# Cross-attention layer and decoder layer with MLP, pipelined over sixteen batches

A Trainium2 kernel in raw Bass, and a series of changes to it. Each change is traced through the code, then its result is given.

Every engine's queue walks the same list `body.steps`, in which up to five batches are in flight at once, and acts on the step kinds it dispatches. TensorE makes projections and scores in PSUM; VectorE's `extremes` moves masked, negated scores into one of three `prob` slots, ScalarE takes the exponentials, GpSimd's `normalize` scales them, and VectorE's `turn_blocks` transposes 32x32 blocks into `blocks`. The sync queue's `exchange` then moves `blocks` into `prob_b`, so that keys lie on partitions for the matmuls of `weigh`. Residual sums and statistics are made in `res` and `mv` on VectorE, `rstd` on GpSimd, and `layer_norm` normalizes `res` in place on VectorE. Semaphores counted per batch (`count(b, per, n)`) or per place order all of this.

## The inputs

The reference program's inputs, by name, type and shape:

~~~text
x: float32 [16, 256, 256]
ctx_1024: float32 [16, 256, 256]
mask_BxSxS2_bf0: bool [16, 256, 256]
mask_SxS_ik1: int32 [256, 256]
L0_xattn_Wq: float32 [256, 1024]
L0_xattn_bq: float32 [1024]
L0_xattn_Wk: float32 [256, 1024]
L0_xattn_bk: float32 [1024]
L0_xattn_Wv: float32 [256, 1024]
L0_xattn_bv: float32 [1024]
L0_xattn_Wo: float32 [1024, 256]
L0_xattn_bo: float32 [256]
L0_xattn_gamma: float32 [256]
L0_xattn_beta: float32 [256]
L1_xattn_q_w: float32 [256, 256]
L1_xattn_q_b: float32 [256]
L1_xattn_k_w: float32 [256, 256]
L1_xattn_k_b: float32 [256]
L1_xattn_v_w: float32 [256, 256]
L1_xattn_v_b: float32 [256]
L1_xattn_o_w: float32 [256, 256]
L1_xattn_o_b: float32 [256]
L1_xattn_cq_w: float32 [256, 256]
L1_xattn_cq_b: float32 [256]
L1_xattn_ck_w: float32 [256, 256]
L1_xattn_ck_b: float32 [256]
L1_xattn_cv_w: float32 [256, 256]
L1_xattn_cv_b: float32 [256]
L1_xattn_co_w: float32 [256, 256]
L1_xattn_co_b: float32 [256]
L1_xattn_lin1_w: float32 [256, 1024]
L1_xattn_lin1_b: float32 [1024]
L1_xattn_lin2_w: float32 [1024, 256]
L1_xattn_lin2_b: float32 [256]
L1_xattn_ln1_g: float32 [256]
L1_xattn_ln1_b: float32 [256]
L1_xattn_ln2_g: float32 [256]
L1_xattn_ln2_b: float32 [256]
L1_xattn_ln3_g: float32 [256]
L1_xattn_ln3_b: float32 [256]
~~~

## The kernel

This version passes the check below. Parts that the changes do not touch are left out, as marked.

~~~python
from contextlib import ExitStack
import numpy as np
import concourse.bass as bass
from concourse import mybir
ALU = mybir.AluOpType
ACT = mybir.ActivationFunctionType
AXIS = mybir.AxisListType
F32 = mybir.dt.float32
F32R = mybir.dt.float32r
BF16 = mybir.dt.bfloat16
I32 = mybir.dt.int32
U8 = mybir.dt.uint8
P = 128
BATCH, TOK, D = 16, 256, 256
TT, DT = TOK // P, D // P
HEADS = 16
PAIRS, QUADS = HEADS // 2, HEADS // 4
DH0, DH1 = 64, D // HEADS
INNER = HEADS * DH0
FF = 1024
SLOT = 32
HALF = 64
EPS = 1e-5
BIG = 2.0 ** 127
SCALE = {"A": DH0 ** -0.5, "B": DH1 ** -0.5, "C": DH1 ** -0.5}
P_RING, B_RING, T_RING = 3, 2, 4
LAG, BLOCKS = 3, 2
DVE_JOBS = {"q": 4, "kc": 1, "wo": 1,
            "qs": 1, "ks": 1, "vs": 1, "os": 1, "qc": 1, "oc": 1, "hd": 1, "y": 1}
ACT_JOBS = {"k": 4, "v": 4, "vc": 1, "x1T": 1, "x2T": 1, "x3T": 1, "h": 3}
STREAM = {**dict.fromkeys(("columns", "mask_in"), "x"),
# ... lines 32 to 35 left out
LN_STEPS = {"ln0": 1, "ln1": 1, "ln2": 1, "ln3": 3}
NEXT = {"a": "b", "b": "c", "c": "m"}
LAST = {"a": 1, "b": 2, "b2": 1, "c": 3, "c2": 2, "c3": 1, "m": 4, "m2": 3, "m3": 2, "m4": 1}
HOME = {"c3": "B"}
class Line:
    def __init__(self, steps, carried):
        self.steps = steps
        self.pairs = {g - len(carried): p[1:] for g, p in enumerate(carried)}
        self.places = 0
    def score(self, *pair):
        self.pairs[self.places] = pair
        self.steps.append(("S",) + pair)
# ... lines 48 to 64 left out
    def step(kind, name, i=0, stream=None):
        return kind, name, i, stream or STREAM[name]
# ... lines 67 to 73 left out
    def here(items):
        return [x for x in items if x[3] in present]
# ... lines 76 to 207 left out
class Body:
    def __init__(self, batches, before=None, base=None):
# ... lines 210 to 221 left out
        self.end = self.base[0] + len(self.pairs), self.base[1] + len(self.banks)
    def batch(self, step):
        return self.batches[step[3]]
    def place(self, step):
        _, name, p, stream = step
        if ("S", name, p, stream) in self.pairs:
            return self.base[0] + self.pairs.index(("S", name, p, stream))
        return self.base[0] - len(self.before.pairs) + self.before.pairs.index(("S", name, p, STREAM[name]))
    def quad(self, step):
        return self.place(step) // 2
    def pair_at(self, place):
        i = place - self.base[0]
        body = self if i >= 0 else self.before
        pair = body.pairs[i]
        return pair, body.batch(pair)
    def slot(self, step, ring):
        return self.place(step) % ring
    def earlier(self, step, back, same):
# ... lines 240 to 251 left out
def program(nc, io):
    with ExitStack() as ctx:
        def sb(name, shape, dt=F32):
            return ctx.enter_context(nc.sbuf_tensor(name, shape, dt))
        def sem(name):
            return ctx.enter_context(nc.semaphore(name))
# ... lines 258 to 299 left out
        bank = lambda n: ctx.enter_context(nc.psum_tensor(n, [P, 512], F32))
# ... lines 301 to 319 left out
        SAVES, PARTS, SPREADS = 4, 4, 8
# ... lines 321 to 337 left out
        k_parts = nc.dram_tensor("k_parts", (BATCH, 2, PARTS, DH1, PAIRS, TOK), F32)
        v_kept = nc.dram_tensor("v_kept", (BATCH, P, TT, D), F32)
# ... lines 340 to 348 left out
        sorted_bias = {n: nc.dram_tensor("bias_" + n, (DT, P), F32) for n in ("q", "k", "cq", "ck")}
        L0, L1 = "L0_xattn_", "L1_xattn_"
        def count(b, per, n):
            return b * per + n
        def jobs_of(name):
            return DVE_JOBS.get(name) or ACT_JOBS[name]
        def bank_of(body, step):
            return ps_g[(body.base[1] + body.banks.index(("J",) + step[1:])) % 3]
        LN_AFTER = {"wo": "ln0", "os": "ln1", "oc": "ln2", "y": "ln3"}
        LN_ROWS = {"ln0": ("g0", "b0"), "ln1": ("g1", "b1"), "ln2": ("g2", "b2"), "ln3": ("g3", "b3")}
        BIAS1 = {"qs": "q", "qc": "cq", "ks": "k", "kc": "ck"}
        def place(p):
            return 4 * (p // 4) + 2 * (p % 2) + (p // 2) % 2
        def score_bank(body, step, i):
            return ps_s[(2 * body.place(step) + i) % 4]
        def bodies():
            body = None
            for n in range(4):
                body = Body(dict(zip("xabcm", range(n, -1, -1))), body)
                yield body
            for n in range(4, BATCH):
                body = Body(dict(zip("xabcm", range(n, -1, -1))), body)
                yield body
            yield Body({s: BATCH - n for s, n in LAST.items()}, body)
        block = ctx.enter_context(nc.Block())
        @block.sync
        def _(sp):
            def load_mask(body, step):
                b = body.batch(step)
                if "a" not in body.present:
                    return
                sp.wait_ge(mask_read, count(b - 1, 1, 1))
                sp.dma_start(mask_u8[:, :, :].unsqueeze(1), m_d[:, bass.ds(b, 1)]).then_inc(m_in, 16)
            def load_residual(body, step):
                b = body.batch(step)
                sp.wait_ge(taken["x1T"], count(b - 1, 1, 1))
                sp.wait_ge(res_ready["ln1"], count(b - 1, 2, 2))
                sp.dma_start(res["ln0"][:, :, :].unsqueeze(1), x_d[:, bass.ds(b, 1)]).then_inc(x_in, 16)
            def load_columns(body, step):
                b = body.batch(step)
                if "a" not in body.present:
                    return
                sp.wait_ge(filled["q"], count(b - 1, 4, 4))
                sp.dma_start(x_t[:, :, :].unsqueeze(1), x_cols[:, bass.ds(b, 1)]).then_inc(x_cols_in, 16)
                for n in ("k", "v", "kc", "vc"):
                    sp.wait_ge(filled[n], count(b - 1, jobs_of(n), jobs_of(n)))
                sp.dma_start(c_t[:, :, :].unsqueeze(1), c_cols[:, bass.ds(b, 1)]).then_inc(c_cols_in, 16)
            def store(body, step):
                b = body.batch(step)
                sp.wait_ge(ln_out["ln3"], count(b, 3, 3))
                sp.dma_start(o_d[:, bass.ds(b, 1)], res["ln3"][:, :, :].unsqueeze(1)).then_inc(out_done, 16)
            def save_cross(body, step):
                b = body.batch(step)
                sp.wait_ge(taken["kc"], count(b, 1, 1))
                for part in range(PARTS):
                    sp.dma_start(k_parts[bass.ds(b, 1), :, part].rearrange("b e r c t -> (r c) b e t"),
                                 k_hl[:, part % 2].unsqueeze(1)).then_inc(k_saved, 16)
                sp.wait_ge(taken["vc"], count(b, 1, 1))
                sp.dma_start(v_kept[bass.ds(b, 1)].rearrange("b p t d -> p b t d"),
                             v_next[:, :, :].unsqueeze(1)).then_inc(v_saved, 16)
            def load_values(body, step):
                b = body.batch(step)
                sp.wait_ge(v_saved, count(b, 16, 16))
                home = HOME.get(step[3], "C")
                if home == "B":
                    sp.wait_ge(weighed["B"], count(b, QUADS, QUADS))
                elif not (isinstance(b, int) and b == 0):
                    sp.wait_ge(weighed["C"], count(b - 1, QUADS, QUADS))
                sp.dma_start(v1[home][:, :, :].unsqueeze(1),
                             v_kept[bass.ds(b, 1)].rearrange("b p t d -> p b t d")).then_inc(v_loaded, 16)
            def home_free(s, b, home):
                if s != home:
                    sp.wait_ge(scored["B"], count(b, HEADS, HEADS))
                elif not (isinstance(b, int) and b == 0):
                    sp.wait_ge(scored[s], count(b - 1, HEADS, HEADS))
            def spread_keys(b):
                sp.wait_ge(taken["ks"], count(b, 1, 1))
                home_free("B", b, "B")
                for part in range(PARTS):
                    for e in range(2):
                        row = HALF * e + DH1 * part
                        sp.dma_start(k4["B"][row:row + DH1, e].bitcast(F32), k_hl[:, part % 2, e]
                                     ).then_inc(spread_k["B"], 16)
            def load_keys(b, home):
                sp.wait_ge(k_saved, count(b, 16 * SAVES, 16 * SAVES))
                home_free("C", b, home)
                for e in range(2):
                    sp.dma_start(k4[home][HALF * e:HALF * (e + 1), e].bitcast(F32),
                                 k_parts[bass.ds(b, 1)].rearrange("b e a r c t -> e (b a r) c t")[e]
                                 ).then_inc(spread_k["C"], 16)
            def spread_queries(s, b, home):
                parts = q_hl if s == "B" else k_hl
                home_free(s, b, home)
                for part in range(PARTS):
                    if part % 2 == 0:
                        sp.wait_ge((q_high[s], taken["qs" if s == "B" else "qc"])[part // 2], count(b, 1, 1))
                    for e in range(2):
                        row = HALF * e + DH1 * part
                        sp.dma_start(q4[home][row:row + DH1].bitcast(F32), parts[:, part // 2, e]
                                     ).then_inc(spread_q[s], 16)
            def exchange(body, step):
                n = body.place(step)
                sp.wait_ge(flipped, n + 1)
                if n >= T_RING:
                    (_, s0, p0, _), b0 = body.pair_at(n - T_RING)
                    sp.wait_ge(weighed[s0], count(b0, QUADS, p0 // 2 + 1))
                for q in range(4):
                    sp.dma_start(prob_b[:, n % T_RING, q, :], blocks[q * SLOT:(q + 1) * SLOT, n % B_RING]
                                 ).then_inc(landed[n % T_RING], 16)
            sp.dma_start(x_t[:, :, :], x_cols[:, 0]).then_inc(x_cols_in, 16)
            sp.dma_start(c_t[:, :, :], c_cols[:, 0]).then_inc(c_cols_in, 16)
            for i in range(4):
# ... lines 461 to 465 left out
                if i == 0:
                    sp.dma_start(res["ln0"][:, :, :], x_d[:, 0]).then_inc(x_in, 16)
                    sp.dma_start(row["bo0"][:, :], io[L0 + "bo"].partition_broadcast(P)).then_inc(w_in["bo0"], 16)
            sp.dma_start(h_t[:, 0:TT, :].bitcast(I32), io["mask_SxS_ik1"].rearrange("(t p) k -> p t k", p=P)
                         ).then_inc(w_in["mask"], 16)
# ... lines 471 to 476 left out
            for n in w1:
# ... lines 478 to 481 left out
                else:
                    sp.dma_start(unsorted.get(n, w1[n])[:, :, :], wide(f"{L1}{n}_w")).then_inc(w_in["attn1"], 16)
            for n, src in (("g0", L0 + "gamma"), ("b0", L0 + "beta"), ("g1", L1 + "ln1_g"),
                           ("b1", L1 + "ln1_b"), ("g2", L1 + "ln2_g"), ("b2", L1 + "ln2_b")):
                sp.dma_start(col[n][:, :], column(src), allow_slow_non_contiguous=True
                             ).then_inc(w_in["small"], 16)
            sp.dma_start(col["l1"][:, :], column(L1 + "lin1_b"), allow_slow_non_contiguous=True
# ... lines 489 to 493 left out
            for n in ("v", "cv"):
                by_rows = io[f"{L1}{n}_b"].rearrange("(e g q) -> e q g", e=2, q=HALF)
                for e in range(2):
                    sp.dma_start(col[n][HALF * e:HALF * (e + 1), :], by_rows[e], allow_slow_non_contiguous=True
                                 ).then_inc(w_in["small"], 16)
            for n, src in (("g0", L0 + "gamma"), ("b0", L0 + "beta"),
                           ("g1", L1 + "ln1_g"),
                           ("b1", L1 + "ln1_b"), ("g2", L1 + "ln2_g"), ("b2", L1 + "ln2_b"),
                           ("g3", L1 + "ln3_g"), ("b3", L1 + "ln3_b")):
                sp.dma_start(row[n][:, :], io[src].partition_broadcast(P)).then_inc(w_in["small"], 16)
            for n, src in (("o", L1 + "o_b"), ("co", L1 + "co_b"), ("l2", L1 + "lin2_b")):
                sp.dma_start(landing[n], io[src].partition_broadcast(P)).then_inc(w_in["small"], 16)
            sp.dma_start(wl1[:, :, :], wide(L1 + "lin1_w")).then_inc(w_in["mlp"], 16)
            sp.dma_start(wl2[:, :, :], wide(L1 + "lin2_w")).then_inc(w_in["mlp"], 16)
            for body in bodies():
                for step in body.steps:
# ... lines 510 to 513 left out
                    elif step[0] == "DMA":
                        what, s, b = step[1], step[2], body.batch(step)
                        home = HOME.get(step[3], s)
                        if what == "q":
                            spread_queries(s, b, home)
# ... lines 519 to 524 left out
        def _(pe):
            def wait_bank_free(body, step):
                past = body.earlier(step, 3, lambda s: s[0] == "J" and s[1] != "mask")
                if past:
                    (_, name, i, _), b = past
                    pe.wait_ge(taken[name], count(b, jobs_of(name), i + 1))
            def product(out, lhs, rhs):
                n = len(lhs)
                for i in range(n):
                    last = nc.tensor.matmul(out, lhs[i], rhs[i], start=i == 0, stop=i == n - 1)
                return last
            def transposes(ps, src):
                for d in range(DT):
                    for t in range(TT):
                        last = nc.tensor.transpose(ps[:, d, t * P:(t + 1) * P],
                                                   src[:, t, d * P:(d + 1) * P], ident[:, :])
                return last
            def columns_out(ps, w, first, src):
                for m in range(2):
                    c = (first + m) * P
                    last = product(ps[:, m, :], [w[:, d, c:c + P] for d in range(DT)],
                                   [src[:, d, :] for d in range(DT)])
                return last
            def tokens_out(ps, src, w, only=range(TT)):
                n = src.shape[1]
                for t in only:
                    last = product(ps[:, t, :], [src[:, d, t * P:(t + 1) * P] for d in range(n)],
                                   [w[:, d, :] for d in range(n)])
                return last
            def first_half(body, step):
                _, name, _, _ = step
                b = body.batch(step)
                ps = two(bank_of(body, step))
                wait_bank_free(body, ("J",) + step[1:])
# ... lines 559 to 567 left out
            def job(body, step):
                _, name, i, _ = step
                if name == "mask":
                    return
                b = body.batch(step)
                first = isinstance(b, int) and b == 0
                ps = two(bank_of(body, step))
# ... lines 575 to 596 left out
                elif name in ("x1T", "x2T", "x3T"):
                    ln = "ln" + str(int(name[1]) - 1)
                    pe.wait_ge(ln_out[ln], count(b, 1, 1))
                    last = transposes(ps, res[ln])
                elif name in ("qs", "ks"):
# ... lines 602 to 621 left out
            def scores(body, step):
                _, s, p, _ = step
                b = body.batch(step)
                if s == "A":
                    pe.wait_ge(taken["q"], count(b, 4, p // 2 + 1))
                    pe.wait_ge(taken["k"], count(b, 4, p // 2 + 1))
                    q, k = q0[:, p % 4, :], k0_ctx[:, p, :]
                else:
# ... lines 630 to 632 left out
                    pe.wait_ge(spread_q[s], count(b, 16 * SPREADS, 16 * SPREADS))
                    home = HOME.get(step[3], s)
                    q, k = q4[home][:, place(p), :], k4[home][:, :, place(p), :]
                past = body.earlier(step, 2, lambda x: x[0] == "S")
                if past:
# ... lines 638 to 651 left out
            def weigh(body, step):
                _, s, quad, _ = step
                b = body.batch(step)
                first = body.place(("S", s, 2 * quad, step[3]))
                for n in (first, first + 1):
                    pe.wait_ge(landed[n % T_RING], 64 * (n // T_RING + 1))
                by_query = [prob_b[:, n % T_RING].rearrange("p q (e t k r) -> p e k t q r", e=2, t=TT, k=TT)
                            for n in (first, first + 1)]
                def weighted(out, w, j, e, kt, **tile):
                    return nc.tensor.matmul(out.rearrange("p (t q r) -> p t q r", t=TT, r=SLOT), w,
                                            by_query[j][:, e, kt], start=kt == 0, stop=kt == TT - 1, **tile)
                if s == "A":
# ... lines 664 to 679 left out
                else:
                    for kt in range(TT):
                        for j in range(4):
                            e, pj = j // 2, j % 2
                            c = SLOT * (4 * e + 2 * (quad // 2) + pj)
                            last = weighted(ps_av[j * SLOT:(j + 1) * SLOT, 0:TOK],
                                            v1[HOME.get(step[3], s)][:, kt, c:c + SLOT], pj, e, kt,
                                            tile_position=(0, j * SLOT))
                last.then_inc(weighed[s], 1)
            pe.wait_ge(ident_ready, 1)
            for body in bodies():
                for step in body.steps:
                    {"J": job, "H": first_half, "S": scores, "W": weigh}.get(
                        step[0], lambda *_: None)(body, step)
        @block.scalar
        def _(act):
# ... lines 696 to 699 left out
            def job(body, step):
                _, name, i, _ = step
                if name not in ACT_JOBS:
                    return
                b = body.batch(step)
                ps = two(bank_of(body, step))
                act.wait_ge(filled[name], count(b, jobs_of(name), i + 1))
# ... lines 707 to 730 left out
            def exps(body, step):
                _, s, p, _ = step
                b = body.batch(step)
                slot = body.slot(step, P_RING)
                for i in range(2):
                    act.wait_ge(masked[s], count(b, HEADS, 2 * p + i + 1))
                    for j in range(2):
                        e, t = (i, j) if s == "A" else (j, i)
                        tile = prob[:, slot, e, t, :]
                        last = nc.scalar.activation(tile, tile, ACT.Exp, bias=ext[:, slot, e, t:t + 1],
                                                    scale=-1.0, accum_out=sums[:, slot, e, t:t + 1])
                    last.then_inc(exped[s], 1)
            def evac_weighed(body, step):
                _, s, quad, _ = step
                b = body.batch(step)
                if s == "A":
                    act.wait_ge(weighed[s], count(b, QUADS, quad + 1))
                    if isinstance(b, int) and b == 0:
                        act.wait_ge(w_in["bias_v"], 16)
                    for j in range(2):
                        c = 2 * quad + j
                        last = nc.scalar.activation(k0_ctx[:, c, :], two(ps_av)[:, j, :], ACT.Identity,
                                                    bias=col["bv0"][:, c:c + 1])
                    last.then_inc(ctx_out[s], 1)
                elif quad % 2 == 0:
                    act.wait_ge(weighed[s], count(b, QUADS, quad + 1))
                    o = quad // 2
                    bias = col["v" if s == "B" else "cv"][:, o:o + 1]
                    nc.scalar.activation(ctx1[s][:, o, :], ps_av[:, 0:TOK], ACT.Identity, bias=bias,
                                         scale=own[:, 0:1]).then_inc(ctx_out[s], 1)
            for body in bodies():
                for step in body.steps:
                    {"J": job, "X": exps, "AV": evac_weighed}.get(
                        step[0], lambda *_: None)(body, step)
                if body.present == {"x", "a"}:
                    act.wait_ge(w_in["small"], 16 * small)
                    act.wait_ge(own_ready, 1)
        @block.vector
        def _(dve):
            nc.vector.memset(eps[:, :], EPS)
            nc.vector.memset(minus_half[:, :], -0.5)
            nc.vector.memset(zero[:, :], 0.0).then_inc(out_done, 16)
            dve.wait_ge(out_done, 16)
            nc.vector.memset(mv["ln0"][:, :, :], 0.0).then_inc(dve_const, 1)
            dve.wait_ge(ident_ready, 1)
            for f in range(2):
                last = nc.vector.tensor_reduce(
                    own[:, f:f + 1], ident[:, :].rearrange("p (j f r) -> p f j r", f=2, r=DH1)[:, f],
                    AXIS.XY, ALU.add)
            last.then_inc(own_ready, 1)
            for s in "BC":
                for e in range(2):
                    last = nc.vector.memset(k4[s][HALF * e:HALF * (e + 1), 1 - e].bitcast(F32), 0.0)
            last.then_inc(halves_cleared, 1)
            dve.wait_ge(w_in["bias0"], 32)
            def constants_of_layer1():
                dve.wait_ge(w_in["small"], 16 * small)
                for n, bias in (("b0", "o"), ("b1", "co"), ("b2", "l2")):
                    last = nc.vector.tensor_tensor(row[n][:, :], row[n][:, :], landing[bias], ALU.add)
                last.then_inc(dve_const, 1)
                dve.wait_ge(w_in["mask"], 16)
                nc.vector.tensor_scalar(mask_b[:, :, :], h_t[:, 0:TT, :].bitcast(I32), 0.0, -BIG,
                                        ALU.not_equal, ALU.mult).then_inc(mask_b_ready, 1)
                dve.wait_ge(mask_b_ready, 1)
                dve.wait_ge(own_ready, 1)
            def held(value):
                return value if isinstance(value, int) else dve.to_reg(value)
            def job(body, step):
                _, name, i, _ = step
                if name == "mask":
                    b = body.batch(step)
                    dve.wait_ge(m_in, count(b, 16, 16))
                    nc.vector.tensor_scalar(mask_a[:, :, :], mask_u8[:, :, :], 0.0, -BIG,
                                            ALU.not_equal, ALU.mult).then_inc(mask_read, 1)
                if name not in DVE_JOBS:
                    return
                b = body.batch(step)
                ps = two(bank_of(body, step))
                dve.wait_ge(filled[name], count(b, jobs_of(name), i + 1))
                if name == "q":
                    bias = col["bq0"][:, 2 * i:2 * i + 2].unsqueeze(2).to_broadcast([P, DT, TOK])
                    nc.vector.tensor_tensor(q0[:, 2 * (i % 2):2 * (i % 2) + 2, :], ps, bias, ALU.add
                                            ).then_inc(taken[name], 1)
                elif name == "vs":
                    nc.vector.tensor_copy(v1["B"][:, :, :], ps).then_inc(taken[name], 1)
                elif name in BIAS1:
                    split(body, step, ps)
                elif name == "hd":
                    for m in range(2):
                        c = FF // P - 2 + m
                        last = nc.vector.tensor_scalar(h_t[:, c, :], ps[:, m, :], col["l1"][:, c:c + 1],
                                                       0.0, ALU.add, ALU.max)
                    last.then_inc(taken[name], 1)
                else:
                    residual(name, b, ps)
            def split(body, step, ps):
                name, b = step[1], body.batch(step)
                s = "B" if name[1] == "s" else "C"
                bias = col[BIAS1[name]]
                parts = q_hl if name == "qs" else k_hl
                high = (q_high if name[0] == "q" else k_high)[s]
                if isinstance(b, int) and b == 0:
                    dve.wait_ge(w_in["small"], 16 * small)
                past = body.earlier(step, 1, lambda x: x[0] == "J" and x[1] in
                                    (("qs",) if name == "qs" else ("ks", "qc", "kc")))
                if past:
                    (_, other, _, _), b0 = past
                    saved = {"qs": spread_q["B"], "qc": spread_q["C"], "ks": spread_k["B"], "kc": k_saved}[other]
                    n = 16 * (SAVES if other == "kc" else SPREADS)
                    dve.wait_ge(saved, count(b0, n, n))
                nc.vector.tensor_tensor(parts[:, 0].bitcast(F32R), ps,
                                        bias[:, :].unsqueeze(2).to_broadcast([P, DT, TOK]),
                                        ALU.add).then_inc(high, 1)
                dve.wait_ge(high, count(b, 1, 1))
                for d in range(DT):
                    last = nc.vector.scalar_tensor_tensor(parts[:, 1, d].bitcast(F32R), ps[:, d, :],
                                                          bias[:, d:d + 1], parts[:, 0, d],
                                                          ALU.add, ALU.subtract)
                last.then_inc(taken[name], 1)
            def residual(name, b, ps):
                ln = LN_AFTER[name]
                y = res[ln]
                n = 1 if ln == "ln0" else 2
                dve.wait_ge(res_ready[ln], count(b, n, n))
                nc.vector.tensor_tensor(y[:, :, :], ps, y[:, :, :], ALU.add).then_inc(taken[name], 1)
                dve.wait_ge(taken[name], count(b, 1, 1))
                for t in range(TT):
                    last = nc.vector.bn_stats(stats[ln][:, t, :], y[:, t, :])
                last.then_inc(ln_dve[ln], 1)
                value = held(count(b, 2, 1))
                dve.wait_ge(dve_const, 1)
                dve.wait_ge(ln_dve[ln], value)
                for t in range(TT):
                    last = nc.vector.bn_aggr(mv[ln][:, t, :], stats[ln][:, t, :])
                last.then_inc(ln_dve[ln], 1)
            def layer_norm(body, step):
                ln = step[1]
                b = body.batch(step)
                y = res[ln]
                dve.wait_ge(ln_rstd[ln], count(b, 2, 2))
                for t in range(TT):
                    last = nc.vector.tensor_scalar(y[:, t, :], y[:, t, :], mv[ln][:, t, 0:1],
                                                   rstd[ln][:, t:t + 1], ALU.subtract, ALU.mult)
                last.then_inc(ln_out[ln], 1)
                if ln != "ln3":
                    return
                g, beta = (row[n][:, :].unsqueeze(1).to_broadcast([P, TT, D]) for n in LN_ROWS[ln])
                dve.wait_ge(ln_out[ln], count(b, 3, 1))
                nc.vector.tensor_tensor(y[:, :, :], y[:, :, :], g, ALU.mult).then_inc(ln_out[ln], 1)
                dve.wait_ge(ln_out[ln], count(b, 3, 2))
                nc.vector.tensor_tensor(y[:, :, :], y[:, :, :], beta, ALU.add).then_inc(ln_out[ln], 1)
            def extremes(body, step):
                _, s, p, _ = step
                b = body.batch(step)
                slot = body.slot(step, P_RING)
                n = body.place(step)
                if n >= P_RING:
                    dve.wait_ge(flipped, n - P_RING + 1)
                if s == "A" and p == 0:
                    dve.wait_ge(mask_read, count(b, 1, 1))
                for i in range(2):
                    value = held(count(b, HEADS, 2 * p + i + 1))
                    dve.wait_ge(dve_const, 1)
                    dve.wait_ge(scored[s], value)
                    for j in range(2):
                        e, t = (i, j) if s == "A" else (j, i)
                        mask = {"A": mask_a[:, t, :], "B": mask_b[:, t, :],
                                "C": zero[:, :].to_broadcast([P, TOK])}[s]
                        last = nc.vector.tensor_tensor_reduce(
                            out=prob[:, slot, e, t, :], in0=two(score_bank(body, step, i))[:, j, :], in1=mask,
                            scale=-SCALE[s], scalar=BIG, op0=ALU.add, op1=ALU.min,
                            accum_out=ext[:, slot, e, t:t + 1])
                    last.then_inc(masked[s], 1)
            def reciprocals(body, step):
                _, s, p, _ = step
                slot = body.slot(step, P_RING)
                dve.wait_ge(exped[s], count(body.batch(step), HEADS, 2 * p + 2))
                nc.vector.reciprocal(recip[:, slot], sums[:, slot]).then_inc(recipd[s], 1)
            def turn_blocks(body, step):
                _, s, p, _ = step
                n = body.place(step)
                dve.wait_ge(normed[s], count(body.batch(step), HEADS, 2 * p + 2))
                if n >= B_RING:
                    dve.wait_ge(landed[(n - B_RING) % T_RING], 64 * ((n - B_RING) // T_RING + 1))
                src = prob[:, body.slot(step, P_RING)].rearrange("p e t (k r g) -> p (e t k) g r", k=TT, r=SLOT)
                out = blocks[:, n % B_RING].rearrange("p g (m q) -> p m g q", q=SLOT)
                nc.vector.transpose(out, src).then_inc(flipped, 1)
            def evac_weighed(body, step):
                _, s, quad, _ = step
                if s == "A" or quad % 2 == 0:
                    return
                b = body.batch(step)
                o = quad // 2
                dve.wait_ge(weighed[s], count(b, QUADS, quad + 1))
                dve.wait_ge(ctx_out[s], count(b, QUADS, quad))
                nc.vector.scalar_tensor_tensor(ctx1[s][:, o, :], ps_av[:, 0:TOK], own[:, 1:2], ctx1[s][:, o, :],
                                               ALU.mult, ALU.add).then_inc(ctx_out[s], 1)
            for body in bodies():
                for step in body.steps:
                    {"J": job, "LN": layer_norm, "S": extremes, "R": reciprocals,
                     "D": turn_blocks,
                     "AV": evac_weighed}.get(step[0], lambda *_: None)(body, step)
                if body.present == {"x", "a"}:
                    constants_of_layer1()
        @block.gpsimd
        def _(pool):
            nc.gpsimd.memset(ident[:, :], 1.0).then_inc(pool_step, 1)
            pool.wait_ge(pool_step, 1)
            nc.gpsimd.affine_select(out=ident[:, :], in_=ident[:, :], compare_op=ALU.is_equal, fill=0.0,
                                    base=0, pattern=[[-1, P]], channel_multiplier=1).then_inc(ident_ready, 1)
            pool.wait_ge(w_in["bo0"], 16)
            pool.wait_ge(dve_const, 1)
            def sort_weights():
                pool.wait_ge(w_in["attn1"], 16 * (len(w1) + 2))
                for n, w in unsorted.items():
                    for d in range(DT):
                        for m in range(2):
                            last = nc.gpsimd.tensor_copy(
                                w1[n][:, d, m * P:(m + 1) * P].rearrange("p (r c) -> p r c", r=DH1),
                                w[:, d, m * P:(m + 1) * P].rearrange("p (c r) -> p r c", r=DH1))
                    last.then_inc(w_sorted, 1)
            def job(body, step):
                _, name, i, _ = step
                if body.present == {"x", "a"} and (name, i) == ("k", 3):
                    sort_weights()
                if name not in LN_AFTER:
                    return
                ln = LN_AFTER[name]
                b = body.batch(step)
                pool.wait_ge(ln_dve[ln], count(b, 2, 2))
                nc.gpsimd.tensor_tensor(var_eps[ln][:, :], mv[ln][:, :, 1], eps[:, :],
                                        ALU.add).then_inc(ln_rstd[ln], 1)
                pool.wait_ge(ln_rstd[ln], count(b, 2, 1))
                nc.gpsimd.tensor_tensor(rstd[ln][:, :], var_eps[ln][:, :], minus_half[:, :],
                                        ALU.pow).then_inc(ln_rstd[ln], 1)
            def next_residual(body, step):
                _, name, half, _ = step
                b = body.batch(step)
                later = not (isinstance(b, int) and b == 0)
                n = int(name[3])
                ln = f"ln{n}"
                out = res[ln][:, :, :]
                over = lambda x: row[x][:, :].unsqueeze(1).to_broadcast([P, TT, D])
                if half == 1:
                    pool.wait_ge(res_ready[ln], count(b, 2, 1))
                    nc.gpsimd.tensor_tensor(out, out, over(f"b{n - 1}"), ALU.add).then_inc(res_ready[ln], 1)
                    return
                if n == 3:
                    pool.wait_ge(out_done, count(b, 16, 16))
                elif later and n:
                    pool.wait_ge(taken[f"x{n + 1}T"], count(b - 1, 1, 1))
                    pool.wait_ge(res_ready[f"ln{n + 1}"], count(b - 1, 2, 2))
                if n == 0:
                    pool.wait_ge(x_in, count(b, 16, 16))
                    nc.gpsimd.tensor_tensor(out, out, over("bo0"), ALU.add).then_inc(res_ready[ln], 1)
                else:
                    pool.wait_ge(ln_out[f"ln{n - 1}"], count(b, 1, 1))
                    nc.gpsimd.tensor_tensor(out, res[f"ln{n - 1}"][:, :, :], over(f"g{n - 1}"), ALU.mult
                                            ).then_inc(res_ready[ln], 1)
            def normalize(body, step):
                _, s, p, _ = step
                slot = body.slot(step, P_RING)
                pool.wait_ge(recipd[s], count(body.batch(step), PAIRS, p + 1))
                for e in range(2):
                    rows = prob[:, slot, e]
                    nc.gpsimd.tensor_tensor(rows, rows, recip[:, slot, e].unsqueeze(2)
                                            .to_broadcast([P, TT, TOK]), ALU.mult).then_inc(normed[s], 1)
            for body in bodies():
                for step in body.steps:
                    {"J": job, "N": next_residual, "R": normalize}.get(
                        step[0], lambda *_: None)(body, step)
                if body.present == {"x", "a"}:
                    pool.wait_ge(w_in["small"], 16 * small)
                    pool.wait_ge(dve_const, 2)
_OUT = (BATCH, TOK, D)
def kernel(**inputs):
    import concourse.bacc as bacc
    from concourse.bass_utils import run_bass_kernel_spmd
    nc = bacc.Bacc("TRN2", target_bir_lowering=False, num_devices=1, dynamic_dma_scratch_size=1024)
    arrays = {n: np.ascontiguousarray(a) for n, a in inputs.items() if n != "ctx_1024"}
    for n, a in (("x_cols", inputs["x"]), ("ctx_cols", inputs["ctx_1024"])):
        arrays[n] = np.ascontiguousarray(np.swapaxes(np.asarray(a), 1, 2))
    io = {n: nc.dram_tensor(n, a.shape, mybir.dt.from_np(a.dtype), kind="ExternalInput").ap()
          for n, a in arrays.items()}
    io["out"] = nc.dram_tensor("out", _OUT, F32, kind="ExternalOutput").ap()
    program(nc, io)
    return run_bass_kernel_spmd(nc, [arrays], core_ids=[0]).results[0]["out"]
~~~

## The check

Each version is built for the chip and then run in the instruction-level simulator with its race detector on. The run must end, and the outputs must be finite and agree with the reference within bounds. A version can fail by a data race (a PSUM bank conflict among them), a semaphore race, a deadlock, NaN or inf, wrong values, a read of memory that it has not written, or a refusal by the build. The simulator fills memory that was never written with NaN and refuses most reads of bytes that still belong to an earlier tile.

## Change 1, to the kernel above

~~~diff
--- before.py
+++ after.py
@@ -863,29 +863,10 @@
                 for t in range(TT):
                     last = nc.vector.bn_aggr(mv[ln][:, t, :], stats[ln][:, t, :])
                 last.then_inc(ln_dve[ln], 1)
-            def layer_norm(body, step):
-                ln = step[1]
-                b = body.batch(step)
-                y = res[ln]
-                dve.wait_ge(ln_rstd[ln], count(b, 2, 2))
-                for t in range(TT):
-                    last = nc.vector.tensor_scalar(y[:, t, :], y[:, t, :], mv[ln][:, t, 0:1],
-                                                   rstd[ln][:, t:t + 1], ALU.subtract, ALU.mult)
-                last.then_inc(ln_out[ln], 1)
-                if ln != "ln3":
-                    return
-                g, beta = (row[n][:, :].unsqueeze(1).to_broadcast([P, TT, D]) for n in LN_ROWS[ln])
-                dve.wait_ge(ln_out[ln], count(b, 3, 1))
-                nc.vector.tensor_tensor(y[:, :, :], y[:, :, :], g, ALU.mult).then_inc(ln_out[ln], 1)
-                dve.wait_ge(ln_out[ln], count(b, 3, 2))
-                nc.vector.tensor_tensor(y[:, :, :], y[:, :, :], beta, ALU.add).then_inc(ln_out[ln], 1)
             def extremes(body, step):
                 _, s, p, _ = step
                 b = body.batch(step)
                 slot = body.slot(step, P_RING)
-                n = body.place(step)
-                if n >= P_RING:
-                    dve.wait_ge(flipped, n - P_RING + 1)
                 if s == "A" and p == 0:
                     dve.wait_ge(mask_read, count(b, 1, 1))
                 for i in range(2):
@@ -927,7 +908,7 @@
                                                ALU.mult, ALU.add).then_inc(ctx_out[s], 1)
             for body in bodies():
                 for step in body.steps:
-                    {"J": job, "LN": layer_norm, "S": extremes, "R": reciprocals,
+                    {"J": job, "S": extremes, "R": reciprocals,
                      "D": turn_blocks,
                      "AV": evac_weighed}.get(step[0], lambda *_: None)(body, step)
                 if body.present == {"x", "a"}:
@@ -963,6 +944,22 @@
                 pool.wait_ge(ln_rstd[ln], count(b, 2, 1))
                 nc.gpsimd.tensor_tensor(rstd[ln][:, :], var_eps[ln][:, :], minus_half[:, :],
                                         ALU.pow).then_inc(ln_rstd[ln], 1)
+            def layer_norm(body, step):
+                ln = step[1]
+                b = body.batch(step)
+                y = res[ln]
+                pool.wait_ge(ln_rstd[ln], count(b, 2, 2))
+                for t in range(TT):
+                    last = nc.gpsimd.tensor_scalar(y[:, t, :], y[:, t, :], mv[ln][:, t, 0:1],
+                                                   rstd[ln][:, t:t + 1], ALU.subtract, ALU.mult)
+                last.then_inc(ln_out[ln], 1)
+                if ln != "ln3":
+                    return
+                g, beta = (row[n][:, :].unsqueeze(1).to_broadcast([P, TT, D]) for n in LN_ROWS[ln])
+                pool.wait_ge(ln_out[ln], count(b, 3, 1))
+                nc.gpsimd.tensor_tensor(y[:, :, :], y[:, :, :], g, ALU.mult).then_inc(ln_out[ln], 1)
+                pool.wait_ge(ln_out[ln], count(b, 3, 2))
+                nc.gpsimd.tensor_tensor(y[:, :, :], y[:, :, :], beta, ALU.add).then_inc(ln_out[ln], 1)
             def next_residual(body, step):
                 _, name, half, _ = step
                 b = body.batch(step)
@@ -997,7 +994,7 @@
                                             .to_broadcast([P, TT, TOK]), ALU.mult).then_inc(normed[s], 1)
             for body in bodies():
                 for step in body.steps:
-                    {"J": job, "N": next_residual, "R": normalize}.get(
+                    {"J": job, "LN": layer_norm, "N": next_residual, "R": normalize}.get(
                         step[0], lambda *_: None)(body, step)
                 if body.present == {"x", "a"}:
                     pool.wait_ge(w_in["small"], 16 * small)
~~~

The change moves `layer_norm` from the vector engine to GpSimd and removes the wait on `flipped` from `extremes`. Two things are to be checked: whether every read of a `prob` slot by `turn_blocks` is over before `extremes` writes that slot again, and whether `layer_norm` in its new queue stays ordered by semaphores against every other access to `res`, `mv` and `rstd`.

`body.slot(step, P_RING)` is the place modulo 3, so places 0 and 3 share slot 0 of `prob`. `turn_blocks` of place 0 reads that slot and raises `flipped` to 1. `extremes` of place 3, pair 3 of A, writes it through `out=prob[:, slot, e, t, :]`, later in the same vector queue. Its remaining waits are `dve_const` and `scored[s]` (7 for `i` 0), which TensorE raises for a filled score bank; neither follows `flipped`. The wait on `landed` in `turn_blocks` begins at place 2, and, taking `BLOCKS` 2 as the distance from a place's scores to its turn (the list's builder is left out), that turn comes after these scores. The Trainium skill's page "VectorE: DVE Perf Modes" says that the gap between two vector ops is no data fence, so queue order leaves this write racing the transpose's read.

`layer_norm` on GpSimd waits for `ln_rstd` at 2b+2, behind `ln_dve` at 2b+2, which covers `res` and `mv`. Readers wait on `ln_out`, and rewrites follow `taken` or `out_done`. That place holds; the data race is on `prob`.

Verdict: it fails with a data race.

Result: the version failed with a data race.

~~~text
RaceCondition: Single-core race (core 0)
WRITE(prob) without proper synchronization with prior op READ(prob) which is DVE instruction #40, but this WRITE is only synchronized with DVE instructions through #30.
Prior Instruction I-14611 : DVE StreamTranspose wait:S[normed_A]>=2 out=[dt.float32@blocks_set:[[2048, 128], [32, 8], [256, 4], [1, 32]]] in=[dt.float32@prob_set:[[3072, 128], [128, 8], [1, 4], [4, 32]]]  update:S[flipped]++1
[cut]
~~~

## Change 2, to the kernel above

~~~diff
--- before.py
+++ after.py
@@ -963,6 +963,22 @@
                 pool.wait_ge(ln_rstd[ln], count(b, 2, 1))
                 nc.gpsimd.tensor_tensor(rstd[ln][:, :], var_eps[ln][:, :], minus_half[:, :],
                                         ALU.pow).then_inc(ln_rstd[ln], 1)
+            def layer_norm(body, step):
+                ln = step[1]
+                b = body.batch(step)
+                y = res[ln]
+                pool.wait_ge(ln_rstd[ln], count(b, 2, 2))
+                for t in range(TT):
+                    last = nc.gpsimd.tensor_scalar(y[:, t, :], y[:, t, :], mv[ln][:, t, 0:1],
+                                                   rstd[ln][:, t:t + 1], ALU.subtract, ALU.mult)
+                last.then_inc(ln_out[ln], 1)
+                if ln != "ln3":
+                    return
+                g, beta = (row[n][:, :].unsqueeze(1).to_broadcast([P, TT, D]) for n in LN_ROWS[ln])
+                pool.wait_ge(ln_out[ln], count(b, 3, 1))
+                nc.gpsimd.tensor_tensor(y[:, :, :], y[:, :, :], g, ALU.mult).then_inc(ln_out[ln], 1)
+                pool.wait_ge(ln_out[ln], count(b, 3, 2))
+                nc.gpsimd.tensor_tensor(y[:, :, :], y[:, :, :], beta, ALU.add).then_inc(ln_out[ln], 1)
             def next_residual(body, step):
                 _, name, half, _ = step
                 b = body.batch(step)
@@ -997,7 +1013,7 @@
                                             .to_broadcast([P, TT, TOK]), ALU.mult).then_inc(normed[s], 1)
             for body in bodies():
                 for step in body.steps:
-                    {"J": job, "N": next_residual, "R": normalize}.get(
+                    {"J": job, "LN": layer_norm, "N": next_residual, "R": normalize}.get(
                         step[0], lambda *_: None)(body, step)
                 if body.present == {"x", "a"}:
                     pool.wait_ge(w_in["small"], 16 * small)
~~~

The change adds a `layer_norm` to the GpSimd queue and its dispatch, while the vector queue keeps its own. Two things are to be checked: whether each tile of `res` is normalized exactly once per batch, with no two engines touching it unordered, and whether the increments of `ln_out` per batch match the counts that its waiters use.

`"LN": layer_norm` now stands in both dispatch tables, and both functions work in place: `y[:, t, :]` is input and output. In batch 0 for `ln0`, each queue waits for the same `ln_rstd[ln]` at 2, and that is all either waits for. GpSimd's view of VectorE comes from `pool.wait_ge(ln_dve[ln], count(b, 2, 2))` in `job`, raised by the last `bn_aggr`. The vector `tensor_scalar` that rewrites `res["ln0"]` is issued after that `bn_aggr`, so nothing GpSimd has waited on covers it. GpSimd reads and rewrites the same rows with no order between the two engines: a data race, and each row would be normalized twice.

`ln_out` is a second fault. It gains 2 per batch for `ln0` to `ln2` and 6 for `ln3`, while `count(b, 1, 1)` and `count(b, 3, 3)` allow 1 and 3. After batch 0, `ln_out["ln0"]` stands at 2, which already meets batch 1's wait. The race is met first, because it lies in the first layer norm of the first batch.

Verdict: it fails with a data race.

Result: the version failed with a data race.

~~~text
RaceCondition: Single-core race (core 0)
READ(res_ln0) without proper synchronization with prior op WRITE(res_ln0) which is DVE instruction #104, but this READ is only synchronized with DVE instructions through #103.
Prior Instruction I-14710 : DVE TensorScalarPtr wait:S[rstd_ln0]>=2 out=[dt.float32@res_ln0_set:[[512, 128], [1, 256]]] in=[dt.float32@res_ln0_set:[[512, 128], [1, 256]], dt.float32@mv_ln0_set:[[4, 128], [1, 1]], dt.float32@rstd_ln0_set:[[2, 128], [1, 1]]] op0=AluOpType.subtract reverse0=False op1=AluOpType.mult reverse1=False apply_transpose=False is_tensor_scalar_addr=False is_scalar_tensor_tensor=False is_tensor_tensor_scan=False negate_second_output=False 
[cut]
~~~

## Change 3, to the kernel above

~~~diff
--- before.py
+++ after.py
@@ -863,22 +863,6 @@
                 for t in range(TT):
                     last = nc.vector.bn_aggr(mv[ln][:, t, :], stats[ln][:, t, :])
                 last.then_inc(ln_dve[ln], 1)
-            def layer_norm(body, step):
-                ln = step[1]
-                b = body.batch(step)
-                y = res[ln]
-                dve.wait_ge(ln_rstd[ln], count(b, 2, 2))
-                for t in range(TT):
-                    last = nc.vector.tensor_scalar(y[:, t, :], y[:, t, :], mv[ln][:, t, 0:1],
-                                                   rstd[ln][:, t:t + 1], ALU.subtract, ALU.mult)
-                last.then_inc(ln_out[ln], 1)
-                if ln != "ln3":
-                    return
-                g, beta = (row[n][:, :].unsqueeze(1).to_broadcast([P, TT, D]) for n in LN_ROWS[ln])
-                dve.wait_ge(ln_out[ln], count(b, 3, 1))
-                nc.vector.tensor_tensor(y[:, :, :], y[:, :, :], g, ALU.mult).then_inc(ln_out[ln], 1)
-                dve.wait_ge(ln_out[ln], count(b, 3, 2))
-                nc.vector.tensor_tensor(y[:, :, :], y[:, :, :], beta, ALU.add).then_inc(ln_out[ln], 1)
             def extremes(body, step):
                 _, s, p, _ = step
                 b = body.batch(step)
@@ -912,7 +896,7 @@
                 dve.wait_ge(normed[s], count(body.batch(step), HEADS, 2 * p + 2))
                 if n >= B_RING:
                     dve.wait_ge(landed[(n - B_RING) % T_RING], 64 * ((n - B_RING) // T_RING + 1))
-                src = prob[:, body.slot(step, P_RING)].rearrange("p e t (k r g) -> p (e t k) g r", k=TT, r=SLOT)
+                src = prob[:, body.slot(step, P_RING)].rearrange("p e t (k g r) -> p (e t k) g r", k=TT, r=SLOT)
                 out = blocks[:, n % B_RING].rearrange("p g (m q) -> p m g q", q=SLOT)
                 nc.vector.transpose(out, src).then_inc(flipped, 1)
             def evac_weighed(body, step):
@@ -927,7 +911,7 @@
                                                ALU.mult, ALU.add).then_inc(ctx_out[s], 1)
             for body in bodies():
                 for step in body.steps:
-                    {"J": job, "LN": layer_norm, "S": extremes, "R": reciprocals,
+                    {"J": job, "S": extremes, "R": reciprocals,
                      "D": turn_blocks,
                      "AV": evac_weighed}.get(step[0], lambda *_: None)(body, step)
                 if body.present == {"x", "a"}:
@@ -963,6 +947,22 @@
                 pool.wait_ge(ln_rstd[ln], count(b, 2, 1))
                 nc.gpsimd.tensor_tensor(rstd[ln][:, :], var_eps[ln][:, :], minus_half[:, :],
                                         ALU.pow).then_inc(ln_rstd[ln], 1)
+            def layer_norm(body, step):
+                ln = step[1]
+                b = body.batch(step)
+                y = res[ln]
+                pool.wait_ge(ln_rstd[ln], count(b, 2, 2))
+                for t in range(TT):
+                    last = nc.gpsimd.tensor_scalar(y[:, t, :], y[:, t, :], mv[ln][:, t, 0:1],
+                                                   rstd[ln][:, t:t + 1], ALU.subtract, ALU.mult)
+                last.then_inc(ln_out[ln], 1)
+                if ln != "ln3":
+                    return
+                g, beta = (row[n][:, :].unsqueeze(1).to_broadcast([P, TT, D]) for n in LN_ROWS[ln])
+                pool.wait_ge(ln_out[ln], count(b, 3, 1))
+                nc.gpsimd.tensor_tensor(y[:, :, :], y[:, :, :], g, ALU.mult).then_inc(ln_out[ln], 1)
+                pool.wait_ge(ln_out[ln], count(b, 3, 2))
+                nc.gpsimd.tensor_tensor(y[:, :, :], y[:, :, :], beta, ALU.add).then_inc(ln_out[ln], 1)
             def next_residual(body, step):
                 _, name, half, _ = step
                 b = body.batch(step)
@@ -997,7 +997,7 @@
                                             .to_broadcast([P, TT, TOK]), ALU.mult).then_inc(normed[s], 1)
             for body in bodies():
                 for step in body.steps:
-                    {"J": job, "N": next_residual, "R": normalize}.get(
+                    {"J": job, "LN": layer_norm, "N": next_residual, "R": normalize}.get(
                         step[0], lambda *_: None)(body, step)
                 if body.present == {"x", "a"}:
                     pool.wait_ge(w_in["small"], 16 * small)
~~~

The change moves `layer_norm` from the vector engine to GpSimd and regroups the key axis in `turn_blocks` from `(k r g)` to `(k g r)`. Two things are to be checked: whether each key that `exchange` lands in `prob_b` sits on the partition where the value operand of `weigh` holds that key, and whether `layer_norm` stays ordered against every other access to `res`, `mv` and `rstd`.

`exchange` copies `blocks[q * SLOT:(q + 1) * SLOT, n % B_RING]`, 32 partitions r of four rows g, onto the 128 partitions of `prob_b`. In flat order, row (r, g) lands on partition 4r+g. The transpose puts element r of a block on partition r, so under `(k r g)` this row is key 128k+4r+g and sits on its own partition. Under `(k g r)` it is key 128k+32g+r. `weigh` contracts it with `v1[HOME.get(step[3], s)][:, kt, c:c + SLOT]`, whose layout is unchanged: partition p holds key 128kt+p. Key 1 (g 0, r 1) lands on partition 4 and weights the value of key 4. 4r+g equals 32g+r only for keys 0 and 127 of each 128, so almost every probability meets the wrong value.

`layer_norm` on GpSimd waits for `ln_rstd` at 2b+2, behind `ln_dve` at 2b+2, which covers the sum in `res` and `bn_aggr` in `mv`. Readers wait on `ln_out`, and rewrites follow `taken` or `out_done`. Nothing races: the outputs stay finite but are wrong.

Verdict: it gives wrong values.

Result: the version gave wrong values.

~~~text
output 0 (16, 256, 256): relative error 2.403e-01 (under 2e-2 is asked for); farthest at (0, 97, 77): 1.9156723022460938 for 4.315537929534912
~~~
